# A change to a kernel

A Trainium2 kernel in raw Bass. Each change is traced through the code before it is run; then its result is given, and at the end why.

## The inputs

From the reference program:

~~~python
kernel_name = 'mk_gnn_preln_d2_gnn_r8_0325d6'
~~~

The reference program's inputs, by name, type and shape:

~~~text
x: float32 [6250, 256]
src: int32 [100000]
dst: int32 [100000]
edge_type_2: int32 [100000]
edge_weight: float32 [100000]
L0_gnn_gat_W: float32 [256, 256]
L0_gnn_att_src: float32 [4, 64]
L0_gnn_att_dst: float32 [4, 64]
L0_gnn_gat_bias: float32 [256]
L0_gnn_prelu1_a: float32 [256]
L0_gnn_Wq: float32 [256, 256]
L0_gnn_bq: float32 [256]
L0_gnn_Wk: float32 [256, 256]
L0_gnn_bk: float32 [256]
L0_gnn_Wv: float32 [256, 256]
L0_gnn_bv: float32 [256]
L0_gnn_Wskip: float32 [256, 256]
L0_gnn_bskip: float32 [256]
L0_gnn_prelu2_a: float32 [256]
L1_gnn_W_src: float32 [256, 256]
L1_gnn_W_dst: float32 [256, 256]
L1_gnn_att_src: float32 [2, 8, 32]
L1_gnn_att_dst: float32 [2, 8, 32]
L1_gnn_bias: float32 [256]
L1_gnn_ln1_g: float32 [256]
L1_gnn_ln1_b: float32 [256]
L1_gnn_ln2_g: float32 [256]
L1_gnn_ln2_b: float32 [256]
L1_gnn_ffn_W1: float32 [1024, 256]
L1_gnn_ffn_b1: float32 [1024]
L1_gnn_ffn_W2: float32 [256, 1024]
L1_gnn_ffn_b2: float32 [256]
~~~

## The kernel

This version passes the check below. Parts that the changes do not touch are left out, as marked.

~~~python
import concourse.bass as bass
from concourse import mybir
from contextlib import ExitStack
F32 = mybir.dt.float32
I32 = mybir.dt.int32
BF16 = mybir.dt.bfloat16
ALU = mybir.AluOpType
ACT = mybir.ActivationFunctionType
DVE_ENGINE = mybir.EngineType.DVE
PE_ENGINE = mybir.EngineType.PE
P = 128
N = 6250
# ... lines 13 to 18 left out
G = 16
HALF = G // 2
VISITS = NT + NB - 1
NBATCH = (VISITS + G - 1) // G
assert NBATCH % 2 == 0
VC = (NBATCH * G + P - 1) // P
# ... lines 25 to 37 left out
WQ = D + 2
EPS = 1e-5
BIGW = ARENA + NB * 3 * WQ // 2
# ... lines 41 to 65 left out
def spread(ap, n):
    return ap.unsqueeze(2).to_broadcast([ap.shape[0], ap.shape[1], n])
def constants(nc, m):
    with ExitStack() as ctx:
        S = Sems(nc, ctx, "const")
        block = ctx.enter_context(nc.Block())
        @block.gpsimd
        def _(pool):
            nc.gpsimd.iota(m.iota[:, :], [[1, P]], base=0, channel_multiplier=0,
                           allow_small_or_imprecise_dtypes=True).then_inc(S["iota"], 1)
            nc.gpsimd.iota(m.pcol[:, :], [[0, 1]], base=0, channel_multiplier=1,
                           allow_small_or_imprecise_dtypes=True).then_inc(S["iota"], 1)
            nc.gpsimd.iota(m.ints[:, :], [[-G, HB]], base=0, channel_multiplier=1).then_inc(S["iota"], 1)
        @block.vector
        def _(dve):
            c = Chain(dve, S["dve"])
            nc.vector.memset(m.half[:, :], -0.5)
            nc.vector.memset(m.ones[:, :], 1.0)
# ... lines 84 to 87 left out
            dve.wait_ge(S["iota"], 3)
            nc.vector.tensor_scalar(m.first_row[:, :], m.ints[:, :], 0, None, ALU.is_equal)
            c.step(nc.vector.tensor_scalar(m.ident[:, :], m.iota[:, :], m.pcol[:, 0:1], None, ALU.is_equal))
def visits(nc, m, dram):
    with ExitStack() as ctx:
        S = Sems(nc, ctx, "meta")
# ... lines 94 to 104 left out
        before = sp_.take(NV // 2).bitcast(BF16)
# ... lines 106 to 110 left out
        ps = m.psum
        block = ctx.enter_context(nc.Block())
        @block.sync
        def _(sp):
# ... lines 115 to 135 left out
            sp.dma_start(dram.segs[:, 0:1].rearrange("(p v) a -> p v a", p=1), bias0.unsqueeze(2), allow_slow_non_contiguous=True).then_inc(S["end"], 16)
            sp.dma_start(dram.firsts.rearrange("(p a) k -> p a k", p=1), firsts[:, 0:2 * NBATCH].rearrange("p (a k) -> p a k", a=2)).then_inc(S["first"], 16)
            sp.wait_ge(S["first"], 16)
            sp.dma_start(m.cont[:, :], dram.firsts[0:1, :].to_broadcast([P, NBATCH])).then_inc(S["end"], 16)
            sp.dma_start(m.first_hot[:, :], dram.firsts[1:2, :].to_broadcast([P, NBATCH])).then_inc(S["end"], 16)
# ... lines 141 to 144 left out
        def _(pool):
            nc.gpsimd.iota(v_idx, [[P, VC]], base=0, channel_multiplier=1,
                           allow_small_or_imprecise_dtypes=True).then_inc(S["iota"], 1)
            nc.gpsimd.iota(v_row, [[1, NV]], base=0, channel_multiplier=0,
                           allow_small_or_imprecise_dtypes=True).then_inc(S["iota"], 1)
# ... lines 150 to 159 left out
        def _(pe):
# ... lines 161 to 165 left out
            for c in range(VC):
                pe.wait_ge(S["chunk"], c + 1)
                pe.wait_ge(S["wrec"], 16 * (c + 1))
                pe.wait_ge(S["summed"], 1)
# ... lines 170 to 175 left out
        def _(dve):
# ... lines 177 to 181 left out
            dve.wait_ge(S["iota"], 2)
# ... lines 183 to 188 left out
                nc.vector.tensor_scalar(before, v_row, v_end[:, c:c + 1], None, ALU.is_gt).then_inc(S["before"], 1)
# ... lines 190 to 194 left out
            nc.vector.tensor_copy(blk128, t_idx).then_inc(S["summed"], 1)
            c_.step(nc.vector.tensor_tensor(blk, v_idx, t_idx, ALU.subtract))
            c_.step(nc.vector.tensor_scalar(blk, blk, float(NB - 1), None, ALU.min))
            dve.wait_ge(S["summed"], 1)
# ... lines 199 to 245 left out
            nc.vector.tensor_tensor(same, first, lastd, ALU.is_equal)
            nc.vector.tensor_tensor(by_batch(bias0)[:, 1:n, :], by_batch(first)[:, 1:n, :],
                                    by_batch(lastd)[:, 0:n - 1, G - 1:G].to_broadcast([1, n - 1, G]), ALU.is_equal)
            nc.vector.memset(outs[:, 0:4, :], 0.0)
            c_.step(nc.vector.tensor_tensor(cont[:, 1:NV], first[:, 1:NV], lastd[:, 0:NV - 1], ALU.is_equal))
# ... lines 251 to 255 left out
            nc.vector.tensor_copy(firsts[:, 0:NBATCH], by_batch(cont)[:, 0:NBATCH, 0])
            nc.vector.tensor_copy(firsts[:, NBATCH:2 * NBATCH], by_batch(rel0)[:, 0:NBATCH, 0])
            c_.step(nc.vector.tensor_scalar(bias0, bias0, -1.0, BIG, ALU.add, ALU.mult))
            nc.vector.tensor_scalar(outs, outs, -1.0, BIG, ALU.add, ALU.mult).then_inc(S["outs"], 1)
            dve.wait_ge(S["end"], 11 * 16)
            c_.step(nc.vector.tensor_scalar(m.first_hot[:, :], m.first_hot[:, :], m.pcol[:, 0:1], None, ALU.is_equal))
class Phase:
    def __init__(self, m, name, heads, table, width, summed, keys, ring):
        self.name, self.H, self.R = name, heads, heads * G
        self.table, self.W, self.WS = table, width, summed
        self.keys = keys
        self.dot = name == "attn"
        self.typed = name == "typed"
        self.ring = ring
        self.masked_at = {"gat": 2, "attn": 4, "typed": 3}[name]
        self.X = m.big[:, 0:ring * width].rearrange("p (v w) -> p v w", w=width)
        self.tab = m.tab_of(keys)
DOT_AHEAD = 28
VISIT_END = NBATCH * G
LEAD = 2 * G
QUARTER = 4
TB = 5
def edge_pass(nc, m, dram, ph):
    H, R, X, K, RING = ph.H, ph.R, ph.X, ph.keys, ph.ring
    RQ = max(R, 32)
    ps = m.psum
    groups = RING // QUARTER
    SB = 3 if ph.dot else 4
    exp_banks = (3, 4, 5)
    per_bank = G if not ph.typed else G // 2
    def sum_ps(v):
        return ps[:, v % SB, 0:ph.WS]
    def expanded_at(g):
        return ps[:, 4 + g // per_bank, (g % per_bank) * 3 * K:(g % per_bank + 1) * 3 * K]
    logit_ps = ps[0:R, 6, 0:P]
    max_ps = ps[:, 6, P:P + R]
    grow_ps = ps[:, 7, 0:H]
    logit, shifted, raw = m.logit[:, 0:R], m.shifted[:, 0:R], m.raw[:, 0:R]
    def by_head(ap):
        return ap.rearrange("p (h g) -> p h g", h=H)
    def by_visit(ap):
# ... lines 297 to 302 stand in the diff
    with ExitStack() as ctx:
        S = Sems(nc, ctx, ph.name)
        block = ctx.enter_context(nc.Block())
        def landed(eng, v):
            eng.wait_ge(S[f"rows{v // QUARTER % groups}"], (v // RING + 1) * QUARTER * 16)
        def batch_at(v):
            k, g = (v + G) // G, v % G
            return k if 0 <= k < NBATCH else None, g
        @block.sync
# ... lines 312 to 318 stand in the diff
                if k >= 2:
                    sp.wait_ge(S["expanded"], (k - 1) * G if ph.dot else k - 1)
                sp.dma_start(m.onehot_t[:, k % 2, :], dram.onehot_t[k, :, :]).then_inc(S[f"onehot_t{k % 2}"], 16)
            def load_positions(k):
                if k >= 2:
                    sp.wait_ge(S["onehot_t"], k - 1)
                sp.dma_start(m.rel_row.bitcast(BF16)[:, k % 2, :], dram.rel16[k * G * P:(k + 1) * G * P].rearrange("(a n) -> a n", a=1).to_broadcast([P, G * P])).then_inc(S[f"positions{k % 2}"], 16)
            def store_onehots(k):
                sp.wait_ge(S["onehot_t"], k + 1)
                sp.dma_start(dram.onehot_t[k, :, :], m.onehot_t[:, k % 2, :]).then_inc(S[f"onehot_stored{k % 2}"], 16)
            def load_segments(k):
                if k >= 2:
                    sp.wait_ge(S["maxes"], k - 1)
                for h in range(H):
                    sp.dma_start(m.seg[h * G:(h + 1) * G, k % 2, :], dram.segs[k * G:(k + 1) * G, :]).then_inc(S[f"segments{k % 2}"], 16)
                for q in range(RQ // 32):
                    sp.dma_start(m.joins[32 * q:32 * q + 1, k % 2, :], dram.joins[k:k + 1, :, :, :].rearrange("k a t g -> k (a t g)")).then_inc(S[f"joins{k % 2}"], 16)
            load_tables(0)
            load_tables(1)
            for k in range(NBATCH):
                if ph.name == "gat":
                    load_positions(k)
                else:
                    load_onehots(k)
                load_segments(k)
                if k + 2 < NBATCH:
                    load_tables(k + 2)
                if ph.name == "gat":
                    store_onehots(k)
            if ph.name == "gat":
                sp.wait_ge(S["onehot_stored0"], NBATCH // 2 * 16)
                sp.wait_ge(S["onehot_stored1"], NBATCH // 2 * 16)
        @block.gpsimd
        def _(pool):
            for v in range(VISIT_END):
                k, g = divmod(v, G)
                if g == 0:
                    pool.wait_ge(S[f"tables{k % TB}"], (k // TB + 1) * 16)
                if v >= RING:
                    pool.wait_ge(S["summed"], v - RING + 1)
                pool.indirect_dma_start(X[:, v % RING, :], None, ph.table,
                                        bass.IndirectOffsetOnAxis(ap=column(k, 0)[:, g:g + 1].bitcast(I32), axis=0)).then_inc(S[f"rows{v // QUARTER % groups}"], 16)
        @block.scalar
        def _(act):
            def weigh(k):
                act.wait_ge(S["grown"], k + 1)
                if k:
                    act.wait_ge(S["rescaled"], k)
                nc.scalar.activation(m.shrink[:, 0:H], grow_ps, ACT.Exp, scale=m.first_hot[:, k:k + 1]).then_inc(S["shrink"], 1)
                act.wait_ge(S["shifted"], k + 1)
                if ph.dot:
                    nc.scalar.activation(m.weight[:, k % 2, 0:G], shifted, ACT.Exp).then_inc(S["weights"], 1)
                    act.wait_ge(S["weights"], k + 1)
                    nc.scalar.activation(m.neg_weight[:, k % 2, 0:G], m.weight[:, k % 2, 0:G], ACT.Copy, scale=-1.0).then_inc(S["neg"], 1)
                    act.wait_ge(S["neg"], k + 1)
                else:
                    nc.scalar.activation(rows_at(k)[:, :, D:D + H], by_visit(shifted), ACT.Exp).then_inc(S["weights"], 1)
            def distance(v):
# ... lines 377 to 406 stand in the diff
                return nc.values_load_multi_w_load_instructions(
                    m.blocks[0:1, v:v + n], engines=[PE_ENGINE], min_val=0, max_val=NB - 1,
                    skip_runtime_bounds_check_because="visits() keeps them within the blocks")[1]
            def expand(v, blk):
                k, g = divmod(v, G)
                if g == 0:
                    if ph.name == "gat":
                        pe.wait_ge(S["onehot_t"], k + 1)
                    else:
                        pe.wait_ge(S[f"onehot_t{k % 2}"], (k // 2 + 1) * 16)
                    if not ph.dot and k:
                        pe.wait_ge(S["taken"], k)
                onehot_t = m.onehot_t[:, k % 2, g * P:(g + 1) * P]
                if ph.dot:
                    if v >= 3:
                        pe.wait_ge(S["dotted"], v - 2)
                    for s in range(3):
                        last = nc.tensor.matmul(ps[:, exp_banks[v % 3], 0:K], onehot_t, ph.tab[:, bass.ds(blk, 1), s, :].rearrange("p a k -> p (a k)"),
                                                start=(s == 0), stop=(s == 2))
                    last.then_inc(S["expanded"], 1)
                    return
                last = nc.tensor.matmul(expanded_at(g), onehot_t, ph.tab[:, bass.ds(blk, 1), :, :].rearrange("p a s k -> p (a s k)"), start=True, stop=True)
                if g == G - 1:
                    last.then_inc(S["expanded"], 1)
            def turn_logits(k):
                pe.wait_ge(S["logits"], k + 1)
                nc.tensor.transpose(logit_ps, logit, m.ident[:, :]).then_inc(S["turned"], 1)
            def turn_max(k):
                pe.wait_ge(S["maxes"], k + 1)
                nc.tensor.transpose(max_ps, m.seg_max[0:R, :], m.ident[0:R, 0:R]).then_inc(S["max_turned"], 1)
                pe.wait_ge(S["growth"], k + 1)
                if k:
                    pe.wait_ge(S["shrink"], k)
                nc.tensor.matmul(grow_ps, m.ones[0:R, :], m.growth[0:R, 0:H], start=True, stop=True).then_inc(S["grown"], 1)
            blks = ()
            for v in range(-2 * LEAD, VISIT_END):
                if ph.dot:
                    u = v + DOT_AHEAD + 1
                    if 0 <= u < VISIT_END:
                        if u % 4 == 0:
                            blks = block_of(u, 4)
                        expand(u, blks[u % 4])
                else:
                    k, g = (v + 2 * G) // G, v % G
                    if 0 <= k < NBATCH and 4 <= g < 12:
                        u = k * G + 2 * (g - 4)
                        if g % 2 == 0:
                            blks = block_of(u, 4)
# ... lines 455 to 466 stand in the diff
                        turn_logits(k)
                    if g == ph.masked_at + 9:
                        turn_max(k)
        @block.vector
        def _(dve):
            seg_bias, first_b, last_b = (lambda k: m.seg[0:R, k % 2, 0:P + 1]), (lambda k: m.seg[0:R, k % 2, P + 1:2 * P + 1]), (lambda k: m.seg[0:R, k % 2, 2 * P + 1:SEG])
            ahead, local, with_first, seg_max = m.ahead[0:R, :], m.local[0:R, :], m.with_first[0:R, :], m.seg_max[0:R, :]
            def joins(k):
                return m.joins[0:RQ, k % 2, :].rearrange("p (a n) -> p a n", a=4)
            def blocks_of(k):
# ... lines 477 to 497 stand in the diff
                dve.wait_ge(S["expanded"], k + 1)
                for q in range(0, G, QUARTER):
                    landed(dve, k * G + q)
                if ph.typed:
                    parts = ps[:, 4:6, 0:8 * 3 * K].rearrange("p a (g s k) -> p a g s k", s=3, k=K)
                    both = m.both.rearrange("p (a g) k -> p a g k", a=2)
                    own = rows_at(k).rearrange("p (a g) w -> p a g w", a=2)[:, :, :, D:D + 2 * H]
                    nc.vector.tensor_tensor(both, own, parts[:, :, :, 0, :], ALU.add).then_inc(S["with_high"], 1)
                    return
                parts = ps[:, 4, 0:G * 3 * K].rearrange("p (g s k) -> p g s k", s=3, k=K)
                nc.vector.tensor_tensor(by_visit(raw), rows_at(k)[:, :, D:D + H], parts[:, :, 0, :], ALU.add).then_inc(S["with_high"], 1)
            def add_part(k, s, after, done):
                dve.wait_ge(S[after], k + 1)
                if ph.typed:
                    parts = ps[:, 4:6, 0:8 * 3 * K].rearrange("p a (g s k) -> p a g s k", s=3, k=K)
                    both = m.both.rearrange("p (a g) k -> p a g k", a=2)
                    nc.vector.tensor_tensor(both, both, parts[:, :, :, s, :], ALU.add).then_inc(S[done], 1)
                    return
                parts = ps[:, 4, 0:G * 3 * K].rearrange("p (g s k) -> p g s k", s=3, k=K)
                nc.vector.tensor_tensor(by_visit(raw), by_visit(raw), parts[:, :, s, :], ALU.add).then_inc(S[done], 1)
            def middle_part(k):
                add_part(k, 1, "with_high", "with_middle")
            def low_part(k):
                add_part(k, 2, "with_middle", "taken")
            def type_zero(k):
                dve.wait_ge(S["taken"], k + 1)
                nc.vector.tensor_copy(by_visit(raw), m.both[:, :, 0:H]).then_inc(S["type_zero"], 1)
            def type_one(k):
                dve.wait_ge(S["type_zero"], k + 1)
                nc.vector.copy_predicated(by_visit(raw), column(k, 4).bitcast(I32).unsqueeze(2).to_broadcast([P, G, H]), m.both[:, :, H:2 * H]).then_inc(S["type_one"], 1)
            def leaky(k):
                dve.wait_ge(S["type_one" if ph.typed else "taken"], k + 1)
                nc.vector.scalar_tensor_tensor(raw, raw, 0.2, raw, ALU.mult, ALU.max).then_inc(S["leaky"], 1)
            def masked(k):
                if ph.dot:
                    dve.wait_ge(S["dotted"], (k + 1) * G)
                    nc.vector.tensor_tensor(logit, raw, column(k, 2), ALU.add).then_inc(S["logits"], 1)
                else:
                    dve.wait_ge(S["leaky"], k + 1)
                    mask = column(k, 2).unsqueeze(1).to_broadcast([P, H, G])
# ... lines 538 to 547 left out
            def ends(k):
                dve.wait_ge(S["local"], k + 1)
                nc.vector.tensor_copy(m.ends[0:R, 0:64].rearrange("p (a n) -> p a n", a=2)[:, :, 0:1],
                                      local[:, 0:P:P - 1].unsqueeze(2)).then_inc(S["ends"], 1)
# ... lines 552 to 557 left out
                nc.vector.tensor_tensor_scan(m.runs[0:RQ, 1:33], joins(k)[:, 0, :], m.ends_t[0:RQ, 32:64], -BIG, ALU.add, ALU.max).then_inc(S["runs"], 1)
                nc.vector.tensor_tensor_scan(m.runs[0:RQ, 33:65][:, ::-1], joins(k)[:, 1, :][:, ::-1], m.ends_t[0:RQ, 0:32][:, ::-1], -BIG, ALU.add, ALU.max).then_inc(S["runs"], 1)
            def from_others(k):
                dve.wait_ge(S["runs"], 2 * k + 2)
                nc.vector.tensor_tensor(m.outer[0:RQ, :].rearrange("p (a n) -> p a n", a=2),
                                        m.runs[0:RQ, 0:68].rearrange("p (a n) -> p a n", a=2)[:, :, 0:32], joins(k)[:, 2:4, :], ALU.add).then_inc(S["outer"], 1)
            def join(k):
                dve.wait_ge(S["outer"], k + 1)
                nc.vector.tensor_tensor(m.joined[0:RQ, 0:64].rearrange("p (a n) -> p a n", a=2), m.outer[0:RQ, :].rearrange("p (a n) -> p a n", a=2),
                                        m.runs[0:RQ, 1:65].rearrange("p (a n) -> p a n", a=2)[:, ::-1, :], ALU.max).then_inc(S["inner"], 1)
            def carry(k):
                dve.wait_ge(S["inner"], k + 1)
                nc.vector.tensor_copy(m.joined[0:RQ, 64:96].rearrange("p (h g) -> p h g", h=2),
                                      m.joined[0:RQ, 32:64].rearrange("p (h g) -> p h g", h=2)[:, :, G - 1:G].to_broadcast([RQ, 2, G])).then_inc(S["carry"], 1)
            def turn_joined(k):
                dve.wait_ge(S["carry"], k + 1)
                nc.vector.transpose(m.joined_t[0:RQ, k % 2, :], m.joined[0:RQ, :]).then_inc(S["joined"], 1)
            def join_first(k):
                dve.wait_ge(S["joined"], k + 1)
                nc.vector.scalar_tensor_tensor(with_first, first_b(k), m.joined_t[0:R, k % 2, 0:1], local, ALU.add, ALU.max).then_inc(S["with_first"], 1)
                nc.vector.tensor_tensor(m.grown[0:R, :], m.joined_t[0:R, (k + 1) % 2, 64:65], m.joined_t[0:R, k % 2, 0:1], ALU.subtract).then_inc(S["shrunk"], 1)
            def join_last(k):
                dve.wait_ge(S["with_first"], k + 1)
                nc.vector.scalar_tensor_tensor(seg_max, last_b(k), m.joined_t[0:R, k % 2, 32:33], with_first, ALU.add, ALU.max).then_inc(S["maxes"], 1)
                dve.wait_ge(S["shrunk"], k + 1)
                nc.vector.tensor_scalar(m.growth[0:R, 0:H], m.first_row[0:R, 0:H], m.grown[0:R, 0:1], m.cont[0:R, k:k + 1], ALU.mult, ALU.mult).then_inc(S["growth"], 1)
            def shift(k):
                dve.wait_ge(S["max_turned"], k + 1)
                if not ph.dot:
                    nc.vector.tensor_tensor(rows_at(k)[:, :, D + H:D + 2 * H], by_visit(max_ps), spread(column(k, 3), H), ALU.mult)
                nc.vector.tensor_tensor(shifted, logit, max_ps, ALU.subtract).then_inc(S["shifted"], 1)
            def edge_scale(k):
                if not ph.typed:
                    return
                dve.wait_ge(S["weights"], k + 1)
                nc.vector.tensor_tensor(m.edge_scale[:, :, 0:H], rows_at(k)[:, :, D:D + H], spread(column(k, 5), H), ALU.mult).then_inc(S["edge_scale"], 1)
            def scale_rows(v):
                k, g = divmod(v, G)
                if g == 0:
                    if ph.typed:
# ... lines 598 to 603 stand in the diff
            def rescale(k, blk):
                dve.wait_ge(S["shrink"], k + 1)
                if k:
                    dve.wait_ge(S["added"], k * G)
                if ph.dot:
                    row = m.acc[:, bass.ds(blk * WA, ph.WS)]
                    nc.vector.tensor_scalar(row, row, m.shrink[:, 0:1], None, ALU.mult).then_inc(S["rescaled"], 1)
                    return
                row = m.acc[:, bass.ds(blk * WA, D)].rearrange("p (h c) -> p h c", h=H)
                den = m.acc[:, bass.ds(blk * WA + D, H)]
                nc.vector.tensor_tensor(row, row, spread(m.shrink[:, 0:H], D // H), ALU.mult)
                nc.vector.tensor_tensor(den, den, m.shrink[:, 0:H], ALU.mult).then_inc(S["rescaled"], 1)
            def add(v, blk):
# ... lines 617 to 623 stand in the diff
            c = ph.masked_at
            summing = {"gat": [(0, 0, source_logits), (0, 1, middle_part), (1, 0, low_part), (1, 1, leaky), (c, 0, masked)],
                       "attn": [(c - 1, 1, masked)],
                       "typed": [(0, 0, source_logits), (0, 1, middle_part), (1, 0, low_part), (1, 1, type_zero), (2, 0, type_one), (2, 1, leaky), (c, 0, masked)]}[ph.name]
            parts = summing + [
                (c + 3, 0, scan_ahead), (c + 3, 1, scan_back), (c + 4, 0, ends), (c + 4, 1, turn_ends), (c + 5, 0, run_scans), (c + 5, 1, from_others),
                (c + 6, 0, join), (c + 6, 1, carry), (c + 7, 0, turn_joined), (c + 7, 1, join_first), (c + 8, 0, join_last),
                (c + 10, 0, shift)]
            nc.vector.memset(m.acc[:, :], 0.0).then_inc(S["cleared"], 1)
            nc.vector.memset(m.joined_t[:, 1, 64:65], -BIG).then_inc(S["cleared"], 1)
            dve.wait_ge(S["cleared"], 2)
            blks, first = (), ()
            for v in range(-3 * G, VISIT_END + 1):
# ... lines 637 to 647 stand in the diff
                        part(k)
                if v >= 1:
                    add(v - 1, blks[(v - 1) % G])
                for at, place, part in parts:
                    if k is not None and (at, place) == (g, 1):
                        part(k)
                if v >= 0 and v % G == 0 and v < VISIT_END:
                    blks = blocks_of(v // G)
                    rescale(v // G, blks[0])
class Space:
    def __init__(self, tensor, at=0):
        self.tensor, self.at = tensor, at
    def take(self, *shape):
        n = 1
        for s in shape:
            n *= s
        ap = self.tensor[:, self.at:self.at + n]
        self.at += n
        assert self.at <= self.tensor.shape[1], self.at
        if len(shape) == 2:
            ap = ap.rearrange("p (a b) -> p a b", a=shape[0])
        if len(shape) == 3:
            ap = ap.rearrange("p (a b c) -> p a b c", a=shape[0], b=shape[1])
        return ap
U = 4
def node_blocks(eng, *stages):
    last = max(lag for lag, _ in stages)
    start = last + U
    start += (NB - start) % U
    def turn(i, r):
        for lag, stage in stages:
            b = i - lag
            if not isinstance(b, int) or 0 <= b < NB:
                stage(b, (r - lag) % U)
    for i in range(start):
        turn(i, i)
    with eng.Fori(0, (NB - start) // U) as j:
        for r in range(start, start + U):
            turn(j * U + r, r)
    for i in range(NB, NB + last):
        turn(i, i)
def landed(eng, sem, b, p):
    eng.wait_ge(sem, (b - p) * (16 // U) + 16)
# ... lines 691 to 696 left out
def use(eng, sem, b, ahead=0):
# ... lines 698 to 702 left out
def as_row(v, n=P):
    return v.rearrange("(a n) -> a n", a=1).to_broadcast([n, v.shape[0]])
def rows_of(t, b, width=None):
    return t[bass.ds(b * P, P), 0:(width or t.shape[1])]
def head_mask_into(nc, m, chain, mask, C, heads):
# ... lines 708 to 710 left out
    chain.step(nc.vector.tensor_scalar(mask, a, 0, None, ALU.is_equal))
# ... lines 712 to 716 left out
def prepare_gat(nc, m, args, sp_):
# ... lines 718 to 723 left out
    ps = m.psum
    with ExitStack() as ctx:
        S = Sems(nc, ctx, "pgat")
# ... lines 727 to 734 left out
        def _(pool):
            nc.gpsimd.iota(m.head_int[:, 0:2 * H0], [[P, 2], [-64, H0]], base=0, channel_multiplier=1).then_inc(S["iota"], 1)
# ... lines 737 to 749 left out
        def _(dve):
            c = Chain(dve, S["dve"])
            dve.wait_ge(S["iota"], 1)
# ... lines 753 to 764 left out
def layernorm_stats(nc, dve, S, x, st, b, idle, tag="ln"):
# ... lines 766 to 770 left out
def inverse_root(nc, pool, S, m, st, b, tag="ln"):
    use(pool, S[tag + "_var"], b)
    nc.gpsimd.tensor_tensor(st[:, 9:10], st[:, 8:9], m.half[:, :], ALU.pow).then_inc(S[tag + "_rstd"], 1)
def nodes_in(nc, m, args, dram, w, sp_):
    x, h, hT, row, st, rest = sp_.take(U, D), sp_.take(U, D), sp_.take(2, D), sp_.take(U, W0), sp_.take(U, 10), sp_.take(NB, H0)
    tab = m.tab_of(H0)
    ps = m.psum
    with ExitStack() as ctx:
        S = Sems(nc, ctx, "in")
# ... lines 780 to 787 left out
        def _(act):
            def relu(b, p):
                use(act, S["turned"], b)
                use(act, S["mm"], b, 2)
                nc.scalar.activation(hT[:, p % 2, :], ps[:, p % 2, 0:D], ACT.Relu).then_inc(S["hT"], 1)
# ... lines 793 to 821 left out
        def _(dve):
            idle = dve.alloc_register("in_idle")
            def stats(b, p):
                landed(dve, S[f"x{p}"], b, p)
# ... lines 826 to 830 left out
            def own_logits(b, p):
                use(dve, S["row"], b)
                nc.vector.tensor_copy(m.self_logit[:, bass.ds(b, 1), 0:2 * H0], row[:, p, D:W0].unsqueeze(1)).then_inc(S["self"], 1)
# ... lines 834 to 837 left out
def acc_rows(m, b, at, n):
    return m.acc[:, bass.ds(b * WA + at, n)]
# ... lines 840 to 843 left out
def head_factors(nc, m, dram, H, src_at, dst_at, eps, sp_, name):
    keep, own = sp_.take(NB, H), sp_.take(NB, H)
    at = sp_.at
    t = [sp_.take(NB, H) for _ in range(5)]
    sp_.at = at
# ... lines 849 to 852 left out
        S = Sems(nc, ctx, name)
# ... lines 854 to 878 left out
def prepare_attn(nc, m, args, sp_):
    w, wskip = sp_.take(2, WQ), sp_.take(2, D)
    qrow, gat_b, slope, skip_b = sp_.take(WQ), sp_.take(D), sp_.take(D), sp_.take(D)
    at = sp_.at
    wq, wk, wq_t, wk_t = sp_.take(2, D), sp_.take(2, D), sp_.take(2, D), sp_.take(2, WQ)
    bq, bqs = sp_.take(2), sp_.take(2, P)
    ps = m.psum
    with ExitStack() as ctx:
        S = Sems(nc, ctx, "pattn")
# ... lines 888 to 898 left out
        def _(pe):
# ... lines 900 to 906 left out
            for r in range(2):
                for c in range(2):
                    nc.tensor.matmul(ps[:, 4 + r, 0:WQ], wq_t[:, c, r * P:(r + 1) * P], wk_t[:, c, :], start=(c == 0), stop=(c == 1))
            for c in range(2):
                last = nc.tensor.matmul(ps[:, 6, 0:WQ], bqs[:, c, :], wk_t[:, c, :], start=(c == 0), stop=(c == 1))
            last.then_inc(S["product"], 1)
        @block.vector
        def _(dve):
# ... lines 915 to 919 left out
            nc.vector.tensor_copy(bqs, spread(bq, P)).then_inc(S["copied"], 1)
            dve.wait_ge(S["product"], 1)
            nc.vector.tensor_scalar(w, ps[:, 4:6, 0:WQ], float(D) ** -0.5, None, ALU.mult)
            nc.vector.tensor_scalar(qrow, ps[:, 6, 0:WQ], float(D) ** -0.5, None, ALU.mult).then_inc(S["done"], 1)
    sp_.at = at
# ... lines 925 to 929 left out
def nodes_mid(nc, m, dram, weights, keep, own, sp_):
    w, wskip, qrow, gat_b, slope, skip_b = weights
    h, t1, x1, skip = sp_.take(U, D), sp_.take(U, D), sp_.take(U, W1), sp_.take(U, D)
    t2, low, xT, q, rest = sp_.take(2, D), sp_.take(2, D), sp_.take(2, D), sp_.take(2, WQ), sp_.take(2, WQ)
    tab = m.tab_of(WQ)
    ps = m.psum
    with ExitStack() as ctx:
        S = Sems(nc, ctx, "mid")
# ... lines 938 to 947 left out
        def _(pool):
            def own_rows(b, p):
                landed(pool, S[f"h{p}"], b, p)
                use(pool, S["joined"], b, 2)
                nc.gpsimd.tensor_tensor(by_heads(t2[:, p % 2, :], H0), by_heads(h[:, p, :], H0), spread(one(own[:, bass.ds(b, 1), :]), D // H0), ALU.mult).then_inc(S["own"], 1)
# ... lines 953 to 975 left out
        def _(pe):
# ... lines 977 to 982 left out
            def project(b, p):
# ... lines 984 to 986 left out
                for at, width, ww in ((2, WQ, w), (4, D, wskip)):
                    for c in range(2):
                        last = nc.tensor.matmul(ps[:, at + p % 2, 0:width], xT[:, p % 2, c * P:(c + 1) * P], ww[:, c, :], start=(c == 0), stop=(c == 1))
# ... lines 990 to 992 left out
        def _(dve):
            def output(b, p):
                use(dve, S["x1"], b, U)
                nc.vector.tensor_tensor(by_heads(t1[:, p, :], H0), by_heads(acc_rows(m, b, 0, D), H0), spread(one(keep[:, bass.ds(b, 1), :]), D // H0), ALU.mult).then_inc(S["kept"], 1)
# ... lines 997 to 1005 left out
            def biased(b, p):
# ... lines 1007 to 1009 left out
                nc.vector.tensor_tensor(q[:, p % 2, :], ps[:, 2 + p % 2, 0:WQ], qrow, ALU.add).then_inc(S["q"], 1)
# ... lines 1011 to 1023 left out
def prepare_typed(nc, m, args, dram, sp_):
# ... lines 1025 to 1027 left out
    at = sp_.at
# ... lines 1029 to 1031 left out
    ps = m.psum
    with ExitStack() as ctx:
        S = Sems(nc, ctx, "ptyped")
# ... lines 1035 to 1047 left out
        def _(pool):
            nc.gpsimd.iota(m.head_int[:, 0:2 * H2], [[P, 2], [-32, H2]], base=0, channel_multiplier=1).then_inc(S["iota"], 1)
# ... lines 1050 to 1063 left out
        def _(dve):
# ... lines 1065 to 1068 left out
            dve.wait_ge(S["iota"], 1)
# ... lines 1070 to 1078 left out
    sp_.at = at
    return w, wv, bv, slope, per_den, share
def nodes_between(nc, m, args, dram, weights, sp_):
# ... lines 1082 to 1087 left out
    ps = m.psum
    with ExitStack() as ctx:
        S = Sems(nc, ctx, "between")
# ... lines 1091 to 1108 left out
        def _(act):
            def normalize_sum(b, p):
                use(act, S["agg_turned"], b, 2)
                nc.scalar.activation(agg[:, p % 2, :], acc_rows(m, b, 0, D), ACT.Copy, scale=per_den[:, bass.ds(b, 1)]).then_inc(S["agg"], 1)
# ... lines 1113 to 1116 left out
            def relu(b, p):
                use(act, S["hn"], b)
                vacated(act, S[f"h_stored{p}"], b, p)
                nc.scalar.activation(h[:, p, :], hn[:, p % 2, :], ACT.Relu).then_inc(S["h"], 1)
            def turned(b, p):
                use(act, S["turned"], b)
                use(act, S["projected"], b, 2)
                nc.scalar.activation(hT[:, p % 2, :], ps[:, 4 + p % 2, 0:D], ACT.Relu).then_inc(S["hT"], 1)
# ... lines 1125 to 1166 left out
        def _(dve):
            idle = dve.alloc_register("between_idle")
            def bias(b, p):
                landed(dve, S[f"skip_loaded{p}"], b, p)
# ... lines 1171 to 1178 left out
            def output(b, p):
# ... lines 1180 to 1182 left out
                landed(dve, S[f"x_loaded{p}"], b, p)
# ... lines 1184 to 1194 left out
            def own_logits(b, p):
                use(dve, S["row"], b)
                nc.vector.tensor_copy(m.self_logit[:, bass.ds(b, 1), :], row[:, p % 2, D:W2].unsqueeze(1)).then_inc(S["self"], 1)
            node_blocks(dve, (8, own_logits), (4, normalize), (3, stats), (2, output), (1, sum_values), (0, bias))
# ... lines 1199 to 1207 left out
    ps = m.psum
    FC = FFN // P
    with ExitStack() as ctx:
        S = Sems(nc, ctx, "pffn")
# ... lines 1212 to 1234 left out
def nodes_ffn(nc, m, args, dram, weights, keep, own, sp_):
# ... lines 1236 to 1242 left out
    ps = m.psum
    with ExitStack() as ctx:
        S = Sems(nc, ctx, "ffn")
# ... lines 1246 to 1258 left out
        def _(pool):
            def own_rows(b, p):
                landed(pool, S[f"xs{p}"], b, p)
                use(pool, S["z"], b, 2)
                nc.gpsimd.tensor_tensor(by_heads(t2[:, p % 2, :], H2), by_heads(xs[:, p, :], H2), spread(one(own[:, bass.ds(b, 1), :]), D // H2), ALU.mult).then_inc(S["own"], 1)
# ... lines 1264 to 1266 left out
                landed(pool, S[f"h{p}"], b, p)
# ... lines 1268 to 1272 left out
            def finish(b, p):
# ... lines 1274 to 1278 left out
                landed(pool, S[f"x2{p}"], b, p)
# ... lines 1280 to 1282 left out
        def _(act):
# ... lines 1284 to 1287 left out
            def gelu(b, p):
                use(act, S["up"], b)
                use(act, S["down"], b, 2)
                for f in range(FC):
                    last = nc.scalar.activation(g[:, p % 2, f, :], ps[:, 2 + 2 * (p % 2) + f // 4, (f % 4) * P:(f % 4 + 1) * P], ACT.Gelu, bias=b1[:, f:f + 1])
# ... lines 1293 to 1322 left out
        def _(dve):
            idle = dve.alloc_register("ffn_idle")
            def attention(b, p):
                use(dve, S["z"], b, 2)
                nc.vector.tensor_tensor(by_heads(t1[:, p % 2, :], H2), by_heads(acc_rows(m, b, 0, D), H2), spread(one(keep[:, bass.ds(b, 1), :]), D // H2), ALU.mult).then_inc(S["kept"], 1)
# ... lines 1328 to 1357 left out
def build_program(nc, x, edges, weights, gat_W, att_src0, att_dst0, gat_bias, prelu1, Wq, bq, Wk, bk, Wv, bv, Wskip, bskip, prelu2,
                  W_src, W_dst, att_src1, att_dst1, bias1, ln1_g, ln1_b, ln2_g, ln2_b, ffn1, b1, ffn2, b2, out):
    args = Held()
    (args.x, args.gat_W, args.att_src0, args.att_dst0, args.gat_bias, args.prelu1) = (x, gat_W, att_src0, att_dst0, gat_bias, prelu1)
    (args.Wq, args.bq, args.Wk, args.bk, args.Wv, args.bv, args.Wskip, args.bskip, args.prelu2) = (Wq, bq, Wk, bk, Wv, bv, Wskip, bskip, prelu2)
    (args.W_src, args.W_dst, args.att_src1, args.att_dst1, args.bias1) = (W_src, W_dst, att_src1, att_dst1, bias1)
    (args.ln1_g, args.ln1_b, args.ln2_g, args.ln2_b, args.W1, args.b1, args.W2, args.b2, args.out) = (ln1_g, ln1_b, ln2_g, ln2_b, ffn1, b1, ffn2, b2, out)
    m, dram = Held(), Held()
    dram.edges, dram.weights = edges, weights
    with ExitStack() as ctx:
        def sb(name, shape, dt=F32):
            return ctx.enter_context(nc.sbuf_tensor(name, shape, dt))
        def dr(name, shape, dt=F32):
            return nc.dram_tensor(name, shape, dt, kind="Internal").ap()
        dram.rel16 = dr("visit_positions", [NV * P], BF16)
        dram.onehot_t = dr("onehots", [NBATCH, P, G * P], BF16)
        dram.scal = dr("visit_scalars", [4, NV])
        dram.tables = dr("edge_tables", [NV // G, P, A * G])
        dram.segs = dr("visit_segments", [NV, SEG])
        dram.joins = dr("visit_joins", [NV // G, 4, 2, G])
        dram.firsts = dr("batch_firsts", [2, NBATCH])
        dram.t0 = dr("table_gat", [NP, W0])
        dram.t1 = dr("table_attn", [NP, W1])
        dram.t2 = dr("table_typed", [NP, W2])
        dram.skip = dr("skip_rows", [NP, D])
        dram.x2 = dr("x_after_layer0", [NP, D])
        dram.h1 = dr("h_layer1", [NP, D])
        m.big = sb("big", [P, BIGW])
        m.arena = m.big[:, 0:ARENA]
        m.acc = sb("acc", [P, NB * WA])
        m.blocks = sb("blocks", [1, NV], I32)
        kept = Space(m.big[:, :], 16384)
        small_tab = kept.take(NB * 3 * H2)
        m.rel_row = kept.take(2, G * P // 2)
        m.self_logit = kept.take(NB, 4 * H2)
        def tab_of(keys):
            whole = m.big[:, ARENA:BIGW] if keys == WQ else small_tab
            return whole.bitcast(BF16)[:, 0:NB * 3 * keys].rearrange("p (b s k) -> p b s k", b=NB, s=3)
        m.tab_of = tab_of
        m.iota, m.pcol, m.ident = sb("iota", [P, P]), sb("pcol", [P, 1]), sb("ident", [P, P])
        m.half, m.ones = sb("half", [P, 1]), sb("ones", [P, P])
        m.ints, m.head_int = sb("ints", [P, HB], I32), sb("head_int", [P, 2 * HB], I32)
        m.first_row = sb("first_row", [P, HB])
# ... lines 1401 to 1407 stand in the diff
        m.runs, m.outer = sb("runs", [P, 68]), sb("outer", [P, 64])
        m.joined, m.joined_t = sb("joined", [P, 96]), sb("joined_t", [P, 2, 96])
# ... lines 1410 to 1416 stand in the diff
        space = Space(m.arena)
        w = prepare_gat(nc, m, args, space)
        nodes_in(nc, m, args, dram, w, space)
        edge_pass(nc, m, dram, Phase(m, "gat", H0, dram.t0, W0, W0, H0, 48))
        space = Space(m.arena)
        keep, own = head_factors(nc, m, dram, H0, 0, H0, 1e-16, space, "fgat")
        w = prepare_attn(nc, m, args, space)
        nodes_mid(nc, m, dram, w, keep, own, space)
        edge_pass(nc, m, dram, Phase(m, "attn", 1, dram.t1, W1, WQ, WQ, 40))
        space = Space(m.arena)
        w = prepare_typed(nc, m, args, dram, space)
        nodes_between(nc, m, args, dram, w, space)
        edge_pass(nc, m, dram, Phase(m, "typed", H2, dram.t2, W2, WA, 2 * H2, 48))
        space = Space(m.arena)
        keep, own = head_factors(nc, m, dram, H2, 0, 2 * H2, 0.0, space, "ftyped")
        w = prepare_ffn(nc, m, args, space)
        nodes_ffn(nc, m, args, dram, w, keep, own, space)
_INS = ["x", "edges", "weights", "L0_gnn_gat_W", "L0_gnn_att_src", "L0_gnn_att_dst", "L0_gnn_gat_bias", "L0_gnn_prelu1_a",
        "L0_gnn_Wq", "L0_gnn_bq", "L0_gnn_Wk", "L0_gnn_bk", "L0_gnn_Wv", "L0_gnn_bv", "L0_gnn_Wskip", "L0_gnn_bskip",
        "L0_gnn_prelu2_a", "L1_gnn_W_src", "L1_gnn_W_dst", "L1_gnn_att_src", "L1_gnn_att_dst", "L1_gnn_bias", "L1_gnn_ln1_g",
        "L1_gnn_ln1_b", "L1_gnn_ln2_g", "L1_gnn_ln2_b", "L1_gnn_ffn_W1", "L1_gnn_ffn_b1", "L1_gnn_ffn_W2", "L1_gnn_ffn_b2"]
def kernel(**inputs):
    import numpy as _np
    import concourse.bacc as _bacc
    from concourse import mybir as _mybir
    from concourse.bass_utils import run_bass_kernel_spmd as _run
    def tiled(a, fill):
        return _np.concatenate([a, _np.full((NT + 1) * P - a.shape[0], fill, a.dtype)]).reshape(NT + 1, P)
    given = {k: _np.ascontiguousarray(v) for k, v in inputs.items()}
    dst = given["dst"]
    given["edges"] = _np.stack([tiled(given["src"], 0), tiled(dst, PAD_NODE), tiled(dst[1:], PAD_NODE),
                                tiled(given["edge_type_2"], 0)], axis=1).reshape(NT + 1, 4 * P)
    given["weights"] = tiled(given["edge_weight"], 0)
    given["x"] = _np.concatenate([given["x"], _np.zeros((NP - N, D), given["x"].dtype)])
    nc = _bacc.Bacc("TRN2", target_bir_lowering=False, num_devices=1)
    arrays, args = {}, []
    for name in _INS:
        a = _np.ascontiguousarray(given[name])
        arrays[f"in_{name}_dram"] = a
# ... lines 1456 to 1460 left out
~~~

## The check

Each version is built for the chip and then run in the instruction-level simulator with its race detector on. The run must end, and the outputs must be finite and agree with the reference within bounds. A version can fail by a data race, a semaphore race, a deadlock, NaN or inf, wrong values, a read of memory that it has not written, or a refusal by the build. The simulator fills memory that was never written with NaN and refuses most reads of bytes that still belong to an earlier tile.

## Change 1, to the kernel above

~~~diff
--- before.py
+++ after.py
@@ -297,6 +297,8 @@
         return ap.rearrange("p (h g) -> p g h", h=H)
     def column(k, a):
         return m.tables[:, k % TB, a * G:(a + 1) * G]
+    def onehot_at(v):
+        return m.onehots[:, v % 4, :] if ph.dot else m.onehots[:, v % 8, :]
     def rows_at(k):
         at = k * G % RING
         return X[:, at:at + G, :]
@@ -312,7 +314,8 @@
         def _(sp):
             def load_tables(k):
                 if k >= TB:
-                    sp.wait_ge(S["distance"], (k + 1 - TB) * G)
+                    if ph.dot:
+                        sp.wait_ge(S["distance"], (k + 1 - TB) * G)
                     sp.wait_ge(S["dotted" if ph.dot else "scaled"], (k + 1 - TB) * G)
                 sp.dma_start(m.tables[:, k % TB, :], dram.tables[k, :, :]).then_inc(S[f"tables{k % TB}"], 16)
             def load_onehots(k):
@@ -377,30 +380,35 @@
                 k, g = divmod(v, G)
                 if g == 0:
                     act.wait_ge(S[f"tables{k % TB}"], (k // TB + 1) * 16)
-                if v >= 4:
-                    act.wait_ge(S["onehot"], v - 3)
+                if v >= SB + 1:
+                    act.wait_ge(S["added"], v - SB)
                 nc.scalar.activation(m.dist[:, v % 4, :], m.iota[:, :], ACT.Abs, scale=-1.0,
                                      bias=column(k, 1)[:, g:g + 1]).then_inc(S["distance"], 1)
             def onehot(v):
                 k, g = divmod(v, G)
                 act.wait_ge(S["distance"], v + 1)
-                if v >= 4:
-                    act.wait_ge(S["summed"], v - 3)
-                if ph.dot:
-                    nc.scalar.activation(m.onehot[:, v % 4, :], m.dist[:, v % 4, :], ACT.Relu,
-                                         scale=m.neg_weight[:, k % 2, g:g + 1], bias=m.weight[:, k % 2, g:g + 1]).then_inc(S["onehot"], 1)
-                else:
-                    nc.scalar.activation(m.onehot[:, v % 4, :], m.dist[:, v % 4, :], ACT.Relu,
-                                         scale=-1.0, bias=m.ones[:, 0:1]).then_inc(S["onehot"], 1)
+                nc.scalar.activation(m.onehots[:, v % 4, :], m.dist[:, v % 4, :], ACT.Relu,
+                                     scale=m.neg_weight[:, k % 2, g:g + 1], bias=m.weight[:, k % 2, g:g + 1]).then_inc(S["onehot"], 1)
+            def transposed_onehot(k):
+                act.wait_ge(S[f"positions{k % 2}"], (k // 2 + 1) * 16)
+                at = m.rel_row.bitcast(BF16)[:, k % 2, :]
+                nc.scalar.activation(at, at, ACT.Abs, scale=-1.0, bias=m.pcol[:, 0:1]).then_inc(S["spacing"], 1)
+                act.wait_ge(S["spacing"], k + 1)
+                if k >= 2:
+                    act.wait_ge(S["expanded"], k - 1)
+                    act.wait_ge(S[f"onehot_stored{k % 2}"], k // 2 * 16)
+                nc.scalar.activation(m.onehot_t[:, k % 2, :], at, ACT.Relu, scale=-1.0, bias=m.ones[:, 0:1]).then_inc(S["onehot_t"], 1)
             weigh_at = G - 1 if ph.dot else G - 2
-            for v in range(-LEAD, VISIT_END):
-                if 0 <= v + 3 < VISIT_END and v + 3 >= 0:
-                    distance(v + 3)
-                if v >= 0:
+            for v in range(-3 * G, VISIT_END):
+                if ph.dot and 0 <= v + 1 < VISIT_END:
+                    distance(v + 1)
+                if ph.dot and v >= 0:
                     onehot(v)
                 k, g = batch_at(v)
                 if k is not None and g == weigh_at:
                     weigh(k)
+                if ph.name == "gat" and v % G == 2 and 0 <= v // G + 2 < NBATCH:
+                    transposed_onehot(v // G + 2)
         @block.tensor
         def _(pe):
             def block_of(v, n):
@@ -455,12 +463,8 @@
                         for i in range(2):
                             expand(u + i, blks[(u + i) % 4])
                 if v >= 0:
-                    pe.wait_ge(S["onehot"], v + 1)
-                    if not ph.dot:
-                        pe.wait_ge(S["scaled"], v + 1)
-                    if v >= SB:
-                        pe.wait_ge(S["added"], v + 1 - SB)
-                    nc.tensor.matmul(sum_ps(v), m.onehot[:, v % 4, :], X[:, v % RING, 0:ph.WS], start=True, stop=True).then_inc(S["summed"], 1)
+                    pe.wait_ge(S["onehot" if ph.dot else "scaled"], v + 1)
+                    nc.tensor.matmul(sum_ps(v), onehot_at(v), X[:, v % RING, 0:ph.WS], start=True, stop=True).then_inc(S["summed"], 1)
                 k, g = batch_at(v)
                 if k is not None:
                     if g == ph.masked_at + 2:
@@ -477,21 +481,16 @@
                 return nc.values_load_multi_w_load_instructions(
                     m.blocks[0:1, k * G:(k + 1) * G], engines=[DVE_ENGINE], min_val=0, max_val=NB - 1,
                     skip_runtime_bounds_check_because="visits() keeps them within the blocks")[1]
-            def transposed_onehot(k):
-                dve.wait_ge(S[f"positions{k % 2}"], (k // 2 + 1) * 16)
-                if k >= 2:
-                    dve.wait_ge(S["expanded"], k - 1)
-                    dve.wait_ge(S[f"onehot_stored{k % 2}"], k // 2 * 16)
-                nc.vector.tensor_scalar(m.onehot_t[:, k % 2, :], m.rel_row.bitcast(BF16)[:, k % 2, :],
-                                        m.pcol[:, 0:1], None, ALU.is_equal).then_inc(S["onehot_t"], 1)
+            def onehots(v):
+                k, g = divmod(v, G)
+                nc.vector.tensor_tensor(m.onehots[:, v % 8:v % 8 + 4, :], m.iota[:, :].unsqueeze(1).to_broadcast([P, 4, P]), spread(column(k, 1)[:, g:g + 4], P), ALU.is_equal)
             def dot(v):
                 dve.wait_ge(S["expanded"], v + 1)
-                landed(dve, v)
-                if v >= 2:
-                    dve.wait_ge(S["dotted"], v - 1)
+                if v % QUARTER == 0:
+                    landed(dve, v)
                 if v % G == 0 and v:
                     dve.wait_ge(S["logits"], v // G)
-                nc.vector.tensor_tensor_reduce(out=m.junk[:, v % 2, 0:K], in0=ps[:, exp_banks[v % 3], 0:K], in1=X[:, v % RING, 0:K], scale=1.0,
+                nc.vector.tensor_tensor_reduce(out=m.junk[:, v % 3, 0:K], in0=ps[:, exp_banks[v % 3], 0:K], in1=X[:, v % RING, 0:K], scale=1.0,
                                                scalar=0.0, op0=ALU.mult, op1=ALU.add,
                                                accum_out=m.raw[:, v % G:v % G + 1]).then_inc(S["dotted"], 1)
             def source_logits(k):
@@ -598,6 +597,8 @@
                         dve.wait_ge(S["edge_scale"], k + 1)
                     else:
                         dve.wait_ge(S["weights"], k + 1)
+                if v >= 4:
+                    dve.wait_ge(S["added"], v - 3)
                 row = X[:, v % RING, 0:D].rearrange("p (h c) -> p h c", h=H)
                 w = m.edge_scale[:, g, 0:H] if ph.typed else X[:, v % RING, D:D + H]
                 nc.vector.tensor_tensor(row, row, spread(w, D // H), ALU.mult).then_inc(S["scaled"], 1)
@@ -617,7 +618,7 @@
                 dve.wait_ge(S["summed"], v + 1)
                 if v % G == 0:
                     dve.wait_ge(S["rescaled"], v // G + 1)
-                else:
+                elif ph.dot or v >= VISIT_END - 3:
                     dve.wait_ge(S["added"], v)
                 row = m.acc[:, bass.ds(blk * WA, ph.WS)]
                 nc.vector.tensor_tensor(row, row, sum_ps(v), ALU.add).then_inc(S["added"], 1)
@@ -637,11 +638,11 @@
                 if not ph.dot and 0 <= v + 2 < VISIT_END:
                     if (v + 2) % G == 0:
                         edge_scale((v + 2) // G)
+                    if (v + 2) % 4 == 0:
+                        onehots(v + 2)
                     scale_rows(v + 2)
                 if ph.dot and 0 <= v + DOT_AHEAD < VISIT_END:
                     dot(v + DOT_AHEAD)
-                if ph.name == "gat" and v % G == 2 and 0 <= v // G + 2 < NBATCH:
-                    transposed_onehot(v // G + 2)
                 k, g = batch_at(v)
                 for at, place, part in parts:
                     if k is not None and (at, place) == (g, 0):
@@ -1401,7 +1402,8 @@
         m.first_hot, m.cont = sb("first_hot", [P, NBATCH]), sb("cont", [P, NBATCH])
         m.tables, m.seg, m.joins = sb("tables", [P, TB, A * G]), sb("seg", [P, 2, SEG]), sb("joins", [P, 2, 4 * 2 * G])
         m.onehot_t = sb("onehot_t", [P, 2, G * P], BF16)
-        m.onehot, m.dist = sb("onehot", [P, 4, P]), sb("dist", [P, 4, P])
+        m.onehots = sb("onehots_or_distances", [P, 8, P])
+        m.dist = m.onehots[:, 4:8, :]
         m.raw, m.logit, m.shifted = sb("raw", [P, P]), sb("logit", [P, P]), sb("shifted", [P, P])
         m.ahead, m.local, m.with_first, m.seg_max = sb("ahead", [P, P]), sb("local", [P, P]), sb("with_first", [P, P]), sb("seg_max", [P, P])
         m.ends, m.ends_t = sb("ends", [P, 64]), sb("ends_t", [P, 64])
@@ -1410,7 +1412,7 @@
         m.grown, m.growth, m.shrink = sb("grown", [P, 1]), sb("growth", [P, HB]), sb("shrink", [P, HB])
         m.both, m.edge_scale = sb("both", [P, G, 2 * HB]), sb("edge_scale", [P, G, HB])
         m.weight, m.neg_weight = sb("weight", [P, 2, G]), sb("neg_weight", [P, 2, G])
-        m.junk = sb("junk", [P, 2, WQ])
+        m.junk = sb("junk", [P, 3, WQ])
         m.psum = ctx.enter_context(nc.psum_tensor("psum", [P, 8, 512], F32))
         constants(nc, m)
         visits(nc, m, dram)
~~~

### Trace

1. Hunks in order.
- `onehot_at` is new: it picks `m.onehots`, slot v % 4 (attn) or v % 8 (gat, typed).
- `load_tables` waits on `distance` only for attn.
- ACT: `distance` now waits on `added`. `onehot` loses its `summed` wait and runs only for attn. `transposed_onehot` moves here, with semaphore `spacing`. The loop starts at -48, and `distance` runs one visit ahead.
- PE: the sum matmul waits on one semaphore only. The `added` wait for its PSUM bank is gone.
- DVE: `onehots(v)` builds four one-hots. `dot` loses its `dotted` wait, waits `landed` every fourth visit and uses `junk` slot v % 3.
- `scale_rows` gains a wait on `added`, and `add` loses its own in most gat/typed visits.
- Buffers: `onehots` has 8 slots with `dist` as slots 4 to 7, and `junk` has 3 slots.

2. Space. Two 4-slot buffers become one 8-slot buffer, so no growth there. `junk` grows by one WQ row, D + 2 floats per partition. The total cannot be formed because constants are left out.

3. Does gat/typed `add` still see the previous add on `m.acc`? At iteration v, `scale_rows(v + 2)` waits `added` >= v - 1, and `add(u)` with u = v - 1 follows on the same queue. It needs `added` >= u, the same number. Iteration 2: scale_rows(4) waits 1, add(1) needs 1. Iteration VISIT_END-3: scale_rows(VISIT_END-1) waits VISIT_END-4, add(VISIT_END-4) needs that. The last three adds have the explicit wait from `v >= VISIT_END - 3`. At v % G == 0, `rescaled` covers it, since `rescale` waits `added` >= k*G. The counts agree everywhere.

4. Is the gat/typed PSUM bank free before matmul(v)? SB = 4; bank v % 4 was read by add(v-4), so `added` >= v - 3 is needed. `scale_rows(v)` waits exactly that before incrementing `scaled`, and PE waits `scaled` >= v + 1. Each v has its own scale_rows, the last included, so no tail is left over.

5. Do the gat/typed one-hot slots get overwritten early? `onehots(8)` writes slots 0 to 3, read by matmuls 0 to 3. It is issued after scale_rows(7), which waited `added` >= 4; add(3) waited `summed` >= 4. Visit 12 follows scale_rows(11), `added` >= 8, and needs visits 4 to 7. Its result reaches PE through the later `scaled` increment on the same DVE queue, which the Trainium skill's PSUM page calls strict FIFO. Operands are fp32 SBUF, [P, 4, P] each, all starting at partition 0; `is_equal` on integer positions gives the same 0 or 1 as relu(1 - |d|).

6. Table reuse without `distance` in gat/typed: `onehots` of group g = 12 precedes scale_rows of g = 12..15, and `load_tables` waits for all G `scaled` counts of that batch. Readers of columns 2 to 5 run earlier on DVE. The gathers have landed by then. Closed.

7. `transposed_onehot` on ACT. The in-place Abs writes bf16 |pcol - pos|; for positions in the block the difference is at most 127, exact, and far ones stay at least 1, so Relu gives 0. `spacing` >= k + 1 orders the two activations. `load_positions(k)` waits `onehot_t` >= k - 1, which follows both. The `onehot_t` slot is guarded by `expanded` >= k - 1 and `onehot_stored`. Could ACT block? At v = -30 it does k = 0, at -14 k = 1, at 2 k = 2; weigh(0) is at v = -2. Batch 2 needs `expanded` >= 1, from PE at v = -21. SP for k = 2 needs maxes >= 1, produced before weigh(0). At v = 16j + 2, batch j is expanded by PE v = 16(j-2) + 11. No cycle appears.

8. `dot` without its `dotted` wait: junk slot v % 3 was last written by dot(v-3). `expand(v)` waits `dotted` >= v - 2 and dot(v) waits `expanded` >= v + 1, so dot(v-3) is complete. `landed` at a multiple of 4 waits for all four rows of the quarter. Closed.

9. attn `dist` and one-hot slots. `distance(v)` waits `added` >= v - 3 (SB = 3), so add(v-4) is done, hence summed(v-4) and onehot(v-4): `dist` slot v % 4 is free. `onehots` slot v % 4 was read by matmul(v-4), finished by the same count. Even at the last visit this count suffices.

10. attn PSUM bank before matmul(v): sum banks are v % 3, and bank v % 3 was read by add(v-3), so `added` >= v - 2 is required. The removed line was `pe.wait_ge(S["added"], v + 1 - SB)`, just that value. What replaces it? PE now waits `onehot` >= v + 1. In ACT's iteration v, `distance(v + 1)` is issued first and waits `added` >= v + 1 - 3 = v - 2; onehot(v) follows in the strict FIFO. v = 3: distance(4) waits 1, needed 1. v = 100: distance(101) waits 98, needed 98.

11. The last trip: L = VISIT_END - 1. `if ph.dot and 0 <= v + 1 < VISIT_END` is false at v = L, so no distance(L + 1) is issued. onehot(L) waits only `distance` >= L + 1. distance(L), from iteration L - 1, waited `added` >= L - 3, which means adds 0 to L-4. Matmul(L) writes bank L % 3, which add(L-3) reads, and that needs `added` >= L - 2. The count is one short.

12. Is there another path from add(L-3) to matmul(L)? On ACT after distance(L) come onehot(L-1) and onehot(L); `batch_at` gives None for k = NBATCH, so there is no weigh. On PE, `expand` ended at v = L - 29, and turn_logits and turn_max are off for the same None. PE has only `pe.wait_ge(S["onehot"...], v + 1)`. On DVE, add(L-3) increments `added` to L - 2, and nobody but DVE waits for that value. So the TensorE write and the VectorE read of one bank are unordered, and a matmul with `start=True` overwrites what the add reads. The Trainium skill's PSUM page says the hardware does not arbitrate such a pair and needs a semaphore guard per bank. In time, two activations usually separate them, but nothing orders them.

13. Weighing. The gat pass comes first and its chains close, including the tail, which `add` treats specially. The attn pass lacks the matching tail guard for its final matmul. The missing edge is present on every schedule, though an actual overlap is only possible, so values would probably stay right. The forecast is a reported data race on a PSUM sum bank at the end of the attn edge pass; a pass remains possible only if the detector judges by actual overlap.

Verdict before the run: it fails with a data race (chance of passing: 24 in 100).

### Result

The version failed with a data race.

~~~text
PsumBankConflict: PSUM bank conflict (core 0): PE WRITE(psum) and the earlier DVE READ(psum) both use PSUM bank 0, partitions 0-31, and nothing orders them: the earlier instruction is DVE instruction #7352 and engine PE is only synchronized with DVE instructions through #7351.
Prior Instruction I-76372 : DVE TensorTensor out=[dt.float32@acc_set:R[DVE_tmp_76377][[13328, 128], [1, 258]]] in=[dt.float32@acc_set:R[DVE_tmp_76377][[13328, 128], [1, 258]], dt.float32@psum_set:[[4096, 128], [1, 258]]] op=AluOpType.add  update:S[attn_added]++1
Current Instruction I-63403 :  PE Matmult wait:S[attn_onehot]>=832 out=[dt.float32@psum_set:[[4096, 128], [1, 258]]] in=[dt.float32@big_set+8060:[[29363, 128], [1, 258]], dt.float32@onehots_or_distances_set+384:[[1024, 128], [1, 128]]] start_tensor_calc=True stop_tensor_calc=True tile_size=(128, 128) tile_position=(0, 0)  update:S[attn_summed]++1
~~~

## Trying a fix

Step 11 found this fault. `attn_onehot` >= 832 makes the PE write matmul(831), whose bank is 831 % 3 = 0; DVE instruction #7352 is then the read in add(828). PE must wait for `added` >= 829 there, whereas distance(831) supplied only 828.

~~~diff
--- before.py
+++ after.py
@@ -465,4 +465,6 @@
                 if v >= 0:
                     pe.wait_ge(S["onehot" if ph.dot else "scaled"], v + 1)
+                    if ph.dot and v == VISIT_END - 1:
+                        pe.wait_ge(S["added"], v + 1 - SB)
                     nc.tensor.matmul(sum_ps(v), onehot_at(v), X[:, v % RING, 0:ph.WS], start=True, stop=True).then_inc(S["summed"], 1)
                 k, g = batch_at(v)
~~~

The last attn matmul now waits for add(828), the last reader of bank 0. No cycle arises, because that add needs only earlier matmuls. The next increment of `added`, by add(829), itself waits for 829, so the new wait brings no semaphore race. No buffer grows. The typed pass, which comes after attn, had not been reached; it shares its slot and bank waits with gat, so a hidden second fault is the smaller risk. Chance of passing: 90 in 100.

The patched version passed the check.

The run confirms the restored order; the patched version was not run on a chip. The patch cures the fault and adds a wait only at the final attn visit. That visit 831 is `VISIT_END - 1` rests on constants that are left out; the pass of a patch that acts only at that visit bears it out. `onehot(v)` for that visit would be another place. Two phrases need correcting: "the last reader of bank 0" holds only before matmul(831), since add(831) reads it later; and "needs only earlier matmuls" omits add(828)'s own wait, `added` >= 828.

## Why change 1 failed

The Trainium skill's PSUM page gives the rule: guard PSUM by semaphore, per bank and 32-partition quadrant; both accesses here cover all 128 partitions of one bank. Before the change, `pe.wait_ge(S["added"], v + 1 - SB)` did so at each visit from SB on.

On a chip, harm is possible: the skill's PSUM page says TensorE and VectorE on one bank are not arbitrated and an overlap raises an error. Two activations usually intervene, so how often it would strike is not run.

The trace in hindsight. Steps 10 to 12 decided it and hold. Step 12's claim that no other path exists is settled by the message. The gat closures of steps 3 to 7 agree with the patched version, which shares that code and passed. Step 13's doubt, whether the detector needs actual overlap, is settled: missing order was enough. Step 2 rested on left-out constants, and the build did not refuse.

To carry over. When a wait that guards a buffer, here a PSUM bank, is moved into a look-ahead instruction, check the last trips, where the look-ahead is no longer issued, and recount the semaphore value that the final access, here a matmul, still inherits.
